# A change to a kernel

A Trainium2 kernel in raw Bass. Each change is traced through the code before it is run; then its result is given, and at the end why.

## The inputs

From the reference program:

~~~python
kernel_name = 'mk_flamingo_gated_d2_seqx_r2_78be30'
~~~

The reference program's inputs, by name, type and shape:

~~~text
x: float32 [8, 100, 512]
ctx_1024: float32 [8, 722, 512]
g_xattn: float32 [2]
g_ffn: float32 [2]
L0_xattn_wq_w: float32 [512, 512]
L0_xattn_wk_w: float32 [512, 512]
L0_xattn_wv_w: float32 [512, 512]
L0_xattn_dense_w: float32 [512, 512]
L0_xattn_wq_b: float32 [512]
L0_xattn_wk_b: float32 [512]
L0_xattn_wv_b: float32 [512]
L0_xattn_dense_b: float32 [512]
L0_ffn_w_gate: float32 [2048, 512]
L0_ffn_w_up: float32 [2048, 512]
L0_ffn_w_down: float32 [512, 2048]
L1_xattn_Wq: float32 [512, 512]
L1_xattn_bq: float32 [512]
L1_xattn_Wk: float32 [512, 512]
L1_xattn_bk: float32 [512]
L1_xattn_Wv: float32 [512, 512]
L1_xattn_bv: float32 [512]
L1_xattn_Wo: float32 [512, 512]
L1_xattn_bo: float32 [512]
L1_xattn_w1: float32 [64, 3]
L1_xattn_b1: float32 [64]
L1_xattn_w2: float32 [64, 64]
L1_xattn_b2: float32 [64]
L1_xattn_w3: float32 [1, 64]
L1_xattn_b3: float32 [1]
L1_ffn_gate_w: float32 [8, 512]
L1_ffn_w_gate: float32 [8, 2048, 512]
L1_ffn_w_up: float32 [8, 2048, 512]
L1_ffn_w_down: float32 [8, 512, 2048]
~~~

## The kernel

This version passes the check below. Parts that the changes do not touch are left out, as marked.

~~~python
from contextlib import ExitStack
import concourse.bass as bass
from concourse import mybir
F32 = mybir.dt.float32
F32R = mybir.dt.float32r
BF16 = mybir.dt.bfloat16
ALU = mybir.AluOpType
ACT = mybir.ActivationFunctionType
AX = mybir.AxisListType.X
P = 128
NB, NQ, D = 8, 100, 512
NK = 722
NH, DH = 16, 32
DC = D // P
HPC = P // DH
KC = (NK + P - 1) // P
# ... lines 17 to 21 left out
BANK = 512
INNER = 2048
NE = 8
CAP = NQ // NE * 2
# ... lines 26 to 30 left out
FREE = 1
# ... lines 32 to 34 left out
def one(ap, i):
    return ap[:, bass.ds(i, 1)]
# ... lines 37 to 40 left out
class Mem:
# ... lines 42 to 48 left out
    def sb(self, name, shape, dt=F32):
        return self.ctx.enter_context(self.nc.sbuf_tensor(f"{self.tag}_{name}", shape, dt))
    def ps(self, name, shape, dt=F32):
        return self.ctx.enter_context(self.nc.psum_tensor(f"{self.tag}_{name}", shape, dt))
# ... lines 53 to 65 left out
        self.before, self.n, self.base = self.n, 0, 0
# ... lines 67 to 70 left out
def setup_stage(nc, S, x, g_xattn, g_ffn, following):
    with ExitStack() as ctx:
# ... lines 73 to 75 left out
        with nc.Block() as block:
            @block.sync
            def _(sp):
                sp.dma_start(gates[:, 0:2], spread(g_xattn, P)).then_inc(x_in, 16)
                sp.dma_start(gates[:, 2:4], spread(g_ffn, P)).then_inc(x_in, 16)
                sp.dma_start(S.X[0:NQ], x.rearrange("b q d -> q b d")).then_inc(x_in, 16)
# ... lines 82 to 84 left out
            def _(pool):
                nc.gpsimd.memset(S.ident[:], 0.0).then_inc(ident_zero, 1)
# ... lines 87 to 91 left out
            def _(dve):
                dve.wait_ge(ident_done, 1)
                nc.vector.tensor_copy(S.identb[:], S.ident[:]).then_inc(gates_done, 1)
            @block.scalar
            def _(act):
                act.wait_ge(x_in, 48)
                nc.scalar.activation(S.tanh_g[:], gates[:], ACT.Tanh).then_inc(gates_done, 1)
def attention_stage(nc, S, layer, ctx_dram, wq, bq, wk, bk, wv, bv, wo, bo, mlp=None, following=()):
    L1 = mlp is not None
    tag = f"at{layer}"
    with ExitStack() as ctx:
        m = Mem(nc, ctx, tag)
        sb, ps, sem = m.sb, m.ps, m.sem
# ... lines 105 to 134 left out
        if L1:
            w1, b1, w2, b2, w3, b3 = mlp
# ... lines 137 to 151 left out
        tb = ps("tb", [P, 2, BANK])
        ob = ps("ob", [P, BANK])
# ... lines 154 to 158 left out
        small_in, ctx_in, dve_own = (sem(n) for n in ("small_in", "ctx_in", "dve_own"))
        var_ready, std_ready, pre_done = (sem(n) for n in ("var_ready", "std_ready", "pre_done"))
# ... lines 161 to 193 left out
        with nc.Block() as block:
            @block.sync
            def _(sp):
# ... lines 197 to 203 left out
                if L1:
# ... lines 205 to 208 left out
                    sp.dma_start(b2_col[:], b2.rearrange("(d a) -> d a", a=1), allow_slow_non_contiguous=True).then_inc(small_in, 16)
# ... lines 210 to 213 left out
                for half in range(2):
                    sp.wait_ge(q_out, DC * (half + 1))
                    for b in range(QB):
                        sp.dma_start(q_dram[half * QB + b].rearrange("p (c q) -> p c q", c=DC), Q_half[half][:, b]).then_inc(q_stored, 16)
                sp.wait_ge(q_stored, 16 * NB)
                def load_queries(b):
                    sp.dma_start(QT[:].rearrange("p c q -> p (c q)"), q_dram[bass.ds(b, 1)].rearrange("a p n -> p (a n)")).then_inc(q_in, 16)
# ... lines 221 to 224 left out
                with sp.Fori(0, NB - 1) as b:
                    sp.wait_ge(front_mm, b * NF + KC)
# ... lines 227 to 232 left out
            def _(pe):
                pe.sem_inc(pT_mm1, FREE)
                pe.sem_inc(pv_mm, FREE)
                pe.sem_inc(xnT_mm, 2 * FREE)
# ... lines 237 to 249 left out
                with pe.Fori(0, NB // 2) as b2:
                    for r in range(2):
                        pe.wait_ge(xn_ready, b2 * 2 + r + 1)
                        pe.wait_ge(xnT_ready, FREE + b2 * 2 + max(r - 1, 0))
# ... lines 254 to 257 left out
                if L1:
                    pe.wait_ge(small_in, 16 * NSMALL)
                    nc.tensor.transpose(mb[0:DM, 0:DM], w2_nat[:], S.ident[0:DM, 0:DM]).then_inc(w2_mm, 1)
                pe.wait_ge(wT_copied, DC)
                pe.wait_ge(xnT_ready, FREE + NB)
                for g in range(QG):
# ... lines 264 to 267 left out
                    half, o = g // DC, g % DC
# ... lines 269 to 276 left out
                def front(b, g, part, first=False):
# ... lines 278 to 289 left out
                    else:
                        if g == KC and part == 0:
                            pe.wait_ge(front_out, b * NF + KC)
                        o, half = (g - KC) // 2, (g - KC) % 2
# ... lines 294 to 299 left out
                def batch(b, final):
                    def next_front(step):
                        if not final:
                            for g, part in FRONT.get(step, ()):
                                front(b + 1, g, part)
# ... lines 305 to 326 left out
                    def transpose_probs(h):
                        pe.wait_ge(exp_done, b * NH + h + 1)
                        for half, mm in enumerate((pT_mm0, pT_mm1)):
                            if h == 0:
                                pe.wait_ge(v_act if half == 0 else v_dve, b * 3 + 3)
                            else:
                                pe.wait_ge(pT_act if half == 0 else pT_dve, FREE + b * NH + h)
# ... lines 334 to 349 left out
                    def transpose_rdenom():
                        pe.wait_ge(rd_ready, b + 1)
                        nc.tensor.transpose(mb[0:NH, 0:NQ], rdenom[0:NQ, :], S.ident[0:NQ, 0:NQ]).then_inc(rdT_mm, 1)
# ... lines 353 to 417 left out
            def _(act):
                act.sem_inc(pT_act, FREE)
                act.sem_inc(xnT_ready, FREE)
                if L1:
                    act.sem_inc(square_act, FREE)
                    act.sem_inc(square_dve, FREE)
                def weights_out(n, wT):
                    for i in range(DC):
                        act.wait_ge(wT_mm, DC * n + i + 1)
                        nc.scalar.copy(wT[:, i, :], wide[:, i, :]).then_inc(wT_copied if n in (0, 3) else whigh_ready, 1)
                weights_out(0, wqT)
                act.wait_ge(var_ready, 1)
                nc.scalar.activation(std[0:NQ, :], std[0:NQ, :], ACT.Sqrt).then_inc(std_ready, 1)
                with act.Fori(0, NB // 2) as b2:
                    for r in range(2):
                        act.wait_ge(xnT_mm, 2 * FREE + b2 * 2 + r + 1)
                        nc.scalar.copy(xnT.rearrange("p c (b r q) -> p b r c q", r=2, q=NQ)[:, bass.ds(b2, 1), r],
                                       tb[:, r, 0:DC * NQ].rearrange("p (a c q) -> p a c q", a=1, c=DC)).then_inc(xnT_ready, 1)
# ... lines 436 to 438 left out
                def front(b, g, first=False):
# ... lines 440 to 446 left out
                    else:
                        o, half = (g - KC) // 2, (g - KC) % 2
                        nc.scalar.activation(KT[:, 0, o, half * KHALF:(half + 1) * KHALF], bank[:, 0:KHALF], ACT.Identity,
                                             bias=bias_k[:, o:o + 1], accum_out=ksum[:, o, half:half + 1]).then_inc(high_done, 1)
                def batch(b, final):
                    def next_front(step):
                        if not final:
                            for g in front_units(step):
                                front(b + 1, g)
                    def values_out(j):
                        act.wait_ge(v_mm, b * KC + j + 1)
                        nc.scalar.copy(V[0:sizes[j], j, :], tb[0:sizes[j], j % 2, :]).then_inc(v_act, 1)
# ... lines 459 to 516 left out
            def _(pool):
# ... lines 518 to 530 left out
                nc.gpsimd.affine_select(out=head_rows[:], in_=head_rows[:], compare_op=ALU.is_ge, fill=0.0, base=0,
                                        pattern=[[1, D]], channel_multiplier=-DH).then_inc(rows_own, 1)
                pool.wait_ge(rows_own, 2)
                nc.gpsimd.affine_select(out=head_rows[:], in_=head_rows[:], compare_op=ALU.is_ge, fill=0.0, base=DH - 1,
                                        pattern=[[-1, D]], channel_multiplier=DH).then_inc(rows_own, 1)
                pool.wait_ge(xn_ready, NB)
                pool.wait_ge(pre_done, 1)
                nc.gpsimd.tensor_tensor(S.X[0:NQ], S.X[0:NQ], bias_o[0:NQ, :].unsqueeze(1).broadcast_to([NQ, NB, D]), ALU.add).then_inc(bias_added, 1)
            @block.vector
            def _(dve):
                dve.sem_inc(pT_dve, FREE)
                dve.sem_inc(x_done, FREE)
# ... lines 543 to 549 left out
                nc.vector.tensor_scalar(std[0:NQ, :], mean_var[0:NQ, :, 1], LN_EPS, None, ALU.add).then_inc(var_ready, 1)
                dve.wait_ge(std_ready, 1)
                link(nc.vector.reciprocal(rstd[0:NQ, :], std[0:NQ, :]))
                with dve.Fori(0, NB // 2) as b2:
                    for r in range(2):
                        b = b2 * 2 + r
                        dve.wait_ge(xnT_mm, b2 * 2 + r + 1)
                        nc.vector.tensor_scalar(xn[0:NQ, r, :].unsqueeze(1), one(S.X[0:NQ], b), one(mean_var[0:NQ], b)[:, :, 0:1].rearrange("p a c -> p (a c)"),
                                                one(rstd[0:NQ], b), ALU.subtract, ALU.mult).then_inc(xn_ready, 1)
# ... lines 559 to 565 left out
                for g in range(QG):
                    half, o = g // DC, g % DC
# ... lines 568 to 570 left out
                    if g == DC:
                        last = nc.vector.tensor_scalar(bias_o[:], bias_o[:], S.tanh_g[:, layer:layer + 1], None, ALU.mult)
# ... lines 573 to 583 left out
                def front(b, g):
                    dve.wait_ge(high_done, b * NF + g + 1)
                    bank = wide[:, g % 4, :]
                    if g < KC:
# ... lines 588 to 590 left out
                    else:
                        o, half = (g - KC) // 2, (g - KC) % 2
                        k = slice(half * KHALF, (half + 1) * KHALF)
                        nc.vector.scalar_tensor_tensor(out=KT[:, 1, o, k], in0=bank[:, 0:KHALF], scalar=bias_k[:, o:o + 1],
                                                       in1=KT[:, 0, o, k].bitcast(F32), op0=ALU.add, op1=ALU.subtract).then_inc(front_out, 1)
                        r = g - KC - 1
# ... lines 597 to 605 left out
                def batch(b, final):
                    def next_front(step):
                        if not final:
                            for g in front_units(step):
                                front(b + 1, g)
                    def values_out(j):
                        dve.wait_ge(v_mm, b * KC + j + 1)
                        nc.vector.tensor_copy(V[0:sizes[j], j, :], tb[0:sizes[j], j % 2, :]).then_inc(v_dve, 1)
                    def probsT_out(h):
                        dve.wait_ge(pT_mm1, FREE + b * NH + h + 1)
                        nc.vector.tensor_scalar(probsT[:, h % 2, HALVES[0]:KC, :], tb[:, 1, 0:HALVES[1] * NQ].rearrange("p (j q) -> p j q", j=HALVES[1]),
# ... lines 617 to 627 left out
                    if not L1:
                        for h in range(NH + LAG + 1):
                            if h == NH + 3:
                                spread_out()
                            if h == 2:
                                for j in range(1, KC, 2):
                                    values_out(j)
                            if h < NH:
                                dve.wait_ge(score_mm, b * NH + h + 1)
                                nc.vector.tensor_reduce(neg_max[0:NQ, h:h + 1].unsqueeze(2), wide[0:NQ, 2 * (h % 2):2 * (h % 2) + 2, 0:KHALF],
# ... lines 638 to 644 left out
                            if h < NH + 3:
                                next_front(h - NH)
                    else:
# ... lines 648 to 651 left out
                        for h in range(NH + 1):
# ... lines 653 to 658 left out
                                dve.wait_ge(score_out, b * NH + h)
                                nc.vector.tensor_scalar(neg_max[0:NQ, h - 1:h], maxs[0:NQ, h - 1:h], -1.0, None, ALU.mult).then_inc(max_ready, 1)
                            if h % 2 == 0 and h >= 2:
                                square(h - 2)
                            if h == 3:
                                link(nc.vector.tensor_reduce(ksum1[:], ksum[:], axis=AX, op=ALU.add))
                                link(nc.vector.tensor_tensor(qk4[:].unsqueeze(1), one(qsum[:], b), ksum1[:].unsqueeze(1), ALU.mult))
# ... lines 666 to 672 stand in the diff
                        link(nc.vector.reciprocal(denom1[0:NQ, :], denom1[0:NQ, :]))
# ... lines 674 to 684 stand in the diff
                        for h in range(NH):
                            if h == NH - 2:
                                invert_denom()
                            probsT_out(h)
                            if h == NH - 1:
                                rdenT_out()
                            next_front(h - 1)
                        spread_out()
                    dve.wait_ge(pv_mm, FREE + b + 1)
                    link(nc.vector.tensor_tensor(OT[:], ob[:, 0:DC * NQ].rearrange("p (c q) -> p c q", c=DC), OT[:], ALU.mult))
                    nc.vector.tensor_tensor(OT[:], OT[:], bias_v[:].unsqueeze(2).broadcast_to([P, DC, NQ]), ALU.add).then_inc(ot_ready, 1)
                    if L1:
                        next_front(NH - 1)
                        next_front(NH)
                    else:
                        next_front(3)
                    dve.wait_ge(y_mm, b + 1)
                    dve.wait_ge(bias_added, 1)
                    xb = one(S.X[0:NQ], b)
                    nc.vector.scalar_tensor_tensor(out=xb, in0=ob[0:NQ, :].unsqueeze(1), scalar=S.tanh_g[0:NQ, layer:layer + 1], in1=xb,
                                                   op0=ALU.mult, op1=ALU.add).then_inc(x_done, 1)
                    if not L1:
                        next_front(4)
# ... lines 708 to 710 left out
                if L1:
                    dve.wait_ge(q_out, QG)
                    for half in range(2):
                        last = nc.vector.tensor_reduce(qsum[:, half * QB:(half + 1) * QB], Q_half[half], axis=AX, op=ALU.add)
# ... lines 715 to 717 left out
                with dve.Fori(0, NB - 1) as b:
# ... lines 719 to 722 left out
class State:
# ... lines 724 to 727 left out
    def place(self, n):
        return self.room[:, n * DC * D:(n + 1) * DC * D].rearrange("p (o i) -> p o i", o=DC)
def square(w):
    return w.rearrange("(o p) i -> p o i", p=P)
def start_state(nc, ctx):
    S = State()
    m = Mem(nc, ctx, "all")
    S.X = m.sb("x", [P, NB, D])
    S.ident = m.sb("ident", [P, P])
    S.identb = m.sb("identb", [P, P], BF16)
    S.ones = m.sb("ones", [P, P])
    S.room = m.sb("room", [P, NH * NK])
    S.room_in = [m.sem(f"room_in{n}") for n in range(3)]
    S.loads = [0, 0, 0]
    S.tanh_g = m.sb("tanh_g", [P, 4])
    return S
def quantised_stage(nc, S, w_gate, w_up, w_down, following):
    with ExitStack() as ctx:
        m = Mem(nc, ctx, "ffn0")
        sb, ps, sem = m.sb, m.ps, m.sem
        RB = INNER // P
        PIECE = 4 * D
        w_f = [S.room[:, 0:RB * D], sb("w_odd", [P, RB * D])]
        w_f.append(w_f[0])
        tern = sb("tern", [P, 2, RB * D], BF16)
        gateT = sb("gateT", [P, DC, INNER], BF16)
        upT = sb("upT", [P, DC, INNER], BF16)
        downT = sb("downT", [P, RB, D], BF16)
# ... lines 756 to 759 left out
        xn, xq = sb("xn", [P, D]), sb("xq", [P, D], BF16)
# ... lines 761 to 763 left out
        sg, hid, hz = sb("sg", [P, 2, BANK]), sb("hid", [P, INNER]), sb("hz", [P, INNER])
# ... lines 765 to 768 left out
        tbank = [ps(f"tbank{i}", [P, 2 * BANK], BF16) for i in range(2)]
        gu = ps("gu", [P, 4, BANK])
        ob = ps("ob", [P, BANK])
        mb = ps("mb", [P, BANK])
        gate_in = list(S.loads)
        w_in = [sem(f"w_in{i}") for i in range(3)]
        (abs_done, part_sum, sum_mm, tern_ready, wT_mm, wT_act, wT_dve, dve_own, var_ready, std_ready) = (sem(n) for n in (
            "abs_done", "part_sum", "sum_mm", "tern_ready", "wT_mm", "wT_act", "wT_dve", "dve_own", "var_ready", "std_ready"))
# ... lines 777 to 785 left out
        with nc.Block() as block:
            @block.sync
            def _(sp):
                sp.dma_start(S.place(3), square(w_gate[3 * D:4 * D])).then_inc(w_in[0], 16)
                sp.dma_start(w_f[1][:].rearrange("p (o i) -> p o i", i=D), w_up.rearrange("(o p) i -> p o i", p=P)).then_inc(w_in[1], 16)
# ... lines 791 to 849 left out
            def _(act):
                act.sem_inc(hqT_out, FREE)
                def weights_out(n, k):
                    act.wait_ge(wT_mm, NT * n + k + 1)
                    nc.scalar.copy(matrix_part(n, k), tbank[k % 2][:]).then_inc(wT_act, 1)
# ... lines 855 to 869 left out
                act.wait_ge(var_ready, 1)
                nc.scalar.activation(std[0:NQ, :], std[0:NQ, :], ACT.Sqrt).then_inc(std_ready, 1)
                def hidden(b):
                    act.wait_ge(xqT_mm, b + 1)
                    nc.scalar.copy(xqT[:], tbank[0][:, 0:DC * P].rearrange("p (c k) -> p c k", c=DC)[:, :, 0:NQ]).then_inc(xqT_ready, 1)
# ... lines 875 to 879 left out
                def down(b):
                    for half in range(2):
                        act.wait_ge(hqT_mm, 2 * b + half + 1)
                        if half == 0:
                            act.wait_ge(y_mm, FREE + b)
                        nc.scalar.copy(hqT[:, 8 * half:8 * half + 8, :], tbank[half][:, 0:8 * NQ].rearrange("p (k q) -> p k q", k=8)).then_inc(hqT_out, 1)
# ... lines 886 to 891 left out
            def _(dve):
                dve.sem_inc(x_done, FREE)
                dve.sem_inc(y_mm, FREE)
                dve.sem_inc(h_part, FREE)
# ... lines 896 to 921 left out
                nc.vector.tensor_scalar(std[0:NQ, :], mean_var[0:NQ, :, 1], LN_EPS, None, ALU.add).then_inc(var_ready, 1)
                dve.wait_ge(std_ready, 1)
# ... lines 924 to 928 left out
                def quantise_rows(b):
                    link(nc.vector.tensor_scalar(xn[0:NQ, :].unsqueeze(1), one(S.X[0:NQ], b),
                                                 one(mean_var[0:NQ], b)[:, :, 0:1].rearrange("p a c -> p (a c)"),
                                                 one(rstd[0:NQ], b), ALU.subtract, ALU.mult))
# ... lines 933 to 937 left out
                def hidden_part(b, n):
                    dve.wait_ge(step_ready, b + 1)
                    dve.wait_ge(silu_done, b * NPC + n + 1)
                    nc.vector.scalar_tensor_tensor(out=hid[0:NQ, n * BANK:(n + 1) * BANK], in0=gu[0:NQ, 2 * (n % 2) + 1, :],
                                                   scalar=gu_step[0:NQ, 1:2], in1=sg[0:NQ, n % 2, :], op0=ALU.mult, op1=ALU.mult).then_inc(h_part, 1)
                def batch(b, left):
# ... lines 944 to 952 left out
                    link(nc.vector.tensor_scalar(y_step[0:NQ, :], h_step[0:NQ, :], w_step[0:NQ, 2:3], S.tanh_g[0:NQ, 2:3], ALU.mult, ALU.mult))
# ... lines 954 to 960 left out
                    xb = one(S.X[0:NQ], b)
                    nc.vector.scalar_tensor_tensor(out=xb, in0=ob[0:NQ, :].unsqueeze(1), scalar=y_step[0:NQ, :], in1=xb,
# ... lines 963 to 970 left out
                with dve.Fori(0, NB - 2) as b:
# ... lines 972 to 976 left out
def mixture_stages(nc, S, gate_w, w_gate, w_up, w_down, out):
    with ExitStack() as ctx:
        m = Mem(nc, ctx, "moe")
        xinT = m.sb("xinT", [P, DC, NE, NB, CAP])
        scatter = m.sb("scatter", [2 * HALF, NB, 2, NQ])
        W = ExpertWeights(m, S, w_gate, w_up, w_down)
        routing_stage(nc, S, gate_w, xinT, scatter, W)
        yT = m.sb("yT", [P, DC, NB, NE, CAP])
        experts_stage(nc, S, W, xinT, yT)
        combine_stage(nc, S, scatter, yT, out)
HALF = NE // 2 * CAP // 2
# ... lines 988 to 991 left out
class ExpertWeights:
    def __init__(self, m, S, w_gate, w_up, w_down):
        self.w_gate, self.w_up, self.w_down = w_gate, w_up, w_down
        size = LOAD * D
        self.places = [S.room[:, n * size:(n + 1) * size] for n in range(NSLOT - 1)] + [m.sb("w_last", [P, size])[:]]
        self.w_in = [m.sem(f"w_in{i}") for i in range(NSLOT)]
    def down_source(self, row):
        return self.w_down.rearrange("e (o p) i -> p (e o) i", p=P)[:, bass.ds(row, 1), :]
    def load(self, sp, e, n, row=None):
        if n < 2 * IB // LOAD:
            w, k = (self.w_gate, self.w_up)[n % 2], LOAD
            src = w[bass.ds(e, 1)].rearrange("a (o p) i -> p (a o) i", p=P)[:, (n // 2) * LOAD:(n // 2 + 1) * LOAD, :]
        else:
            src, k = self.down_source(e * DC + n - 2 * IB // LOAD if row is None else row), 1
        sp.dma_start(self.places[n % NSLOT].rearrange("p (o i) -> p o i", o=k), src).then_inc(self.w_in[n % NSLOT], 16)
def routing_stage(nc, S, gate_w, xinT, scatter, W):
    PAIRS = NB * NE
    with ExitStack() as ctx:
        m = Mem(nc, ctx, "route")
        sb, ps, sem = m.sb, m.ps, m.sem
# ... lines 1012 to 1019 stand in the diff
        affT, work = sb("affT", [PAIRS, NQ]), sb("work", [PAIRS, NQ])
        best = sb("best", [PAIRS, 3, 8])
        maskT = sb("maskT", [PAIRS, NQ])
        mask, rank = sb("mask", [P, PAIRS]), sb("rank", [P, PAIRS])
        upto = sb("upto", [P, NQ])
# ... lines 1025 to 1039 stand in the diff
                sp.dma_start(gw[:], gate_w).then_inc(gw_in, 16)
                for n in range(NSLOT):
                    W.load(sp, 0, n)
            @block.gpsimd
            def _(pool):
                nc.gpsimd.memset(upto[:], 1.0).then_inc(pool_own, 1)
                pool.wait_ge(pool_own, 1)
                nc.gpsimd.affine_select(out=upto[:], in_=upto[:], compare_op=ALU.is_ge, fill=0.0, base=0,
                                        pattern=[[1, NQ]], channel_multiplier=-1).then_inc(pool_own, 1)
                nc.gpsimd.iota(slot[:], [[1, CAP]], base=1, channel_multiplier=0,
# ... lines 1050 to 1070 stand in the diff
                pe.wait_ge(mask_ready, 1)
                nc.tensor.transpose(lb[0:NQ, 0:PAIRS], maskT[:], S.ident[0:PAIRS, 0:PAIRS]).then_inc(mask_mm, 1)
# ... lines 1073 to 1110 stand in the diff
                for b in range(NB):
                    last = nc.vector.bn_aggr(mean_var[0:NQ, b, :], stats[0:NQ, b, :])
                link(last)
# ... lines 1114 to 1128 stand in the diff
                dve.wait_ge(exp_done, 1)
                link(nc.vector.tensor_reduce(total[0:NQ, :], logits[0:NQ], axis=AX, op=ALU.add))
                link(nc.vector.reciprocal(total[0:NQ, :], total[0:NQ, :]))
                nc.vector.tensor_tensor(aff[0:NQ, :].rearrange("p (b e) -> p b e", b=NB), logits[0:NQ],
                                        total[0:NQ, :].unsqueeze(2).broadcast_to([NQ, NB, NE]), ALU.mult).then_inc(aff_ready, 1)
                dve.wait_ge(affT_mm, 1)
                nc.vector.tensor_copy(affT[:], rb[0:PAIRS, 0:NQ])
                link(nc.vector.tensor_copy(work[:], rb[0:PAIRS, 0:NQ]))
                for k in range(CAP // 8):
                    link(nc.vector.max(best[:, k, :], work[:]))
                    link(nc.vector.match_replace(work[:], best[:, k, :], work[:], -1.0))
                nc.vector.tensor_scalar(maskT[:], work[:], 0.0, None, ALU.is_lt).then_inc(mask_ready, 1)
                dve.wait_ge(mask_mm, 1)
                nc.vector.tensor_copy(mask[0:NQ, :], lb[0:NQ, 0:PAIRS]).then_inc(mask_out, 1)
                dve.wait_ge(rank_mm, 1)
                dve.wait_ge(mask_out, 1)
                link(nc.vector.tensor_tensor(rank[0:NQ, :], rb[0:NQ, 0:PAIRS], mask[0:NQ, :], ALU.mult))
                hot = onehot[0:NQ].rearrange("p b (e s) -> p (b e) s", e=NE)
                link(nc.vector.tensor_tensor(hot, rank[0:NQ, :].unsqueeze(2).broadcast_to([NQ, PAIRS, CAP]),
# ... lines 1148 to 1164 stand in the diff
    with ExitStack() as ctx:
        m = Mem(nc, ctx, "exp")
        sb, ps, sem = m.sb, m.ps, m.sem
        w_nat = W.places
        wT = sb("wT", [P, 4, BANK])
        xe = sb("xe", [P, DC, SLOTS])
        sg = sb("sg", [P, 2, SLOTS])
        hT = sb("hT", [P, IB, SLOTS])
        tb = ps("tb", [P, 4, BANK])
        hb = ps("hb", [P, 2, BANK])
        yb = ps("yb", [P, 2, BANK])
# ... lines 1176 to 1183 left out
        with nc.Block() as block:
            @block.sync
            def _(sp):
                with sp.Fori(0, NE - 1) as e:
# ... lines 1188 to 1196 left out
                for n in range(NSLOT, NL):
                    sp.wait_ge(t_mm, (NE - 1) * NGRP + last_group(n - NSLOT) + 1)
                    W.load(sp, NE - 1, n)
            @block.tensor
            def _(pe):
                pe.sem_inc(h_mm, FREE)
                with pe.Fori(0, NE) as e:
                    def transposes(u):
                        for g in (2 * u, 2 * u + 1):
# ... lines 1206 to 1209 left out
                            for t in range(4):
                                if g < 2 * IB:
                                    at = (u % LOAD) * D + t * P
                                else:
                                    at = ((g - 2 * IB) % 4) * 4 * P + t * P
                                last = nc.tensor.transpose(tb[:, g % 4, t * P:(t + 1) * P], w_nat[n % NSLOT][:, at:at + P], S.ident[:])
# ... lines 1216 to 1248 left out
            def weights_out(eng, copy, e, g, done):
                eng.wait_ge(t_mm, e * NGRP + g + 1)
                copy(wT[:, g % 4, :], tb[:, g % 4, :]).then_inc(done, 1)
            @block.scalar
            def _(act):
                act.sem_inc(wT_act, FREE)
                with act.Fori(0, NE) as e:
                    for u in range(NU + 1):
                        if u < NU:
                            weights_out(act, nc.scalar.copy, e, 2 * u, wT_act)
# ... lines 1259 to 1264 left out
            def _(dve):
                dve.sem_inc(wT_dve, FREE)
                dve.sem_inc(h_ready, FREE)
                dve.sem_inc(y_out, FREE)
                def take_tokens(e):
                    nc.vector.tensor_copy(xe[:].rearrange("p c (a n) -> p c a n", a=1),
                                          xinT[:, :, bass.ds(e, 1)].rearrange("p c a b s -> p c a (b s)")).then_inc(xe_ready, 1)
                with dve.Fori(0, NE) as e:
                    dve.wait_ge(h_mm, FREE + e * IB)
                    take_tokens(e)
                    for u in range(NU + 1):
# ... lines 1276 to 1281 left out
                        if u > IB and (u - IB) % 2 == 0:
                            d = (u - IB) // 2 - 1
                            dve.wait_ge(y_mm, e * DC + d + 1)
                            nc.vector.tensor_copy(yT[:, d, :, bass.ds(e, 1), :],
                                                  yb[:, d % 2, 0:SLOTS].rearrange("p (b a s) -> p b a s", b=NB, a=1)).then_inc(y_out, 1)
def combine_stage(nc, S, scatter, yT, out):
    with ExitStack() as ctx:
# ... lines 1289 to 1317 stand in the diff
                act.sem_inc(out_done[0], 16 * FREE)
                act.sem_inc(out_done[1], 16 * FREE)
# ... lines 1320 to 1343 stand in the diff
        weights = lambda a: [square(w) for w in (a[0], a[2], a[4])]
        setup_stage(nc, S, x, g_xattn, g_ffn, weights(a0))
        attention_stage(nc, S, 0, ctx_1024, *a0, following=[square(f0[0][n * D:(n + 1) * D]) for n in range(3)])
        quantised_stage(nc, S, *f0, weights(a1))
        attention_stage(nc, S, 1, ctx_1024, *a1, mlp=mlp)
        mixture_stages(nc, S, *f1, out)
_A0 = ["L0_xattn_" + n for n in ("wq_w", "wq_b", "wk_w", "wk_b", "wv_w", "wv_b", "dense_w", "dense_b")]
_F0 = ["L0_ffn_" + n for n in ("w_gate", "w_up", "w_down")]
_A1 = ["L1_xattn_" + n for n in ("Wq", "bq", "Wk", "bk", "Wv", "bv", "Wo", "bo")]
_MLP = ["L1_xattn_" + n for n in ("w1", "b1", "w2", "b2", "w3", "b3")]
_F1 = ["L1_ffn_" + n for n in ("gate_w", "w_gate", "w_up", "w_down")]
def kernel(**inputs):
# ... lines 1356 to 1365 left out
    out = nc.dram_tensor("out_0_dram", (NB, NQ, D), F32, kind="ExternalOutput").ap()
# ... lines 1367 to 1369 left out
~~~

## The check

Each version is built for the chip and then run in the instruction-level simulator with its race detector on. The run must end, and the outputs must be finite and agree with the reference within bounds. A version can fail by a data race, a semaphore race, a deadlock, NaN or inf, wrong values, a read of memory that it has not written, or a refusal by the build. The simulator fills memory that was never written with NaN and refuses most reads of bytes that still belong to an earlier tile.

## Change 1, to the kernel above

~~~diff
--- before.py
+++ after.py
@@ -666,7 +666,7 @@
                                 link(nc.vector.tensor_tensor(qk_heads[:], qk4[:].unsqueeze(2).broadcast_to([P, DC, HPC]),
                                                              group[:].unsqueeze(1).broadcast_to([P, DC, HPC]), ALU.mult))
                             for j in V_AFTER.get(h, ()):
-                                if j % 2 == 1:
+                                if j % 2 == 1 and h < NH:
                                     values_out(j)
                         dve.wait_ge(square_act, FREE + (b + 1) * (NH // 2))
                         dve.wait_ge(square_dve, FREE + (b + 1) * (NH // 2))
@@ -674,11 +674,12 @@
                         link(nc.vector.tensor_tensor(sqsum[0:NQ, :], sqsum[0:NQ, :], denom1[0:NQ, :], ALU.mult))
                         link(nc.vector.tensor_tensor(sqsum[0:NQ, :], sqsum[0:NQ, :], denom1[0:NQ, :], ALU.mult))
                         nc.vector.tensor_scalar(varr[0:NQ, :], sqsum[0:NQ, :], -1.0 / NK, 1.0 / (NK - 1), ALU.add, ALU.mult).then_inc(stat_ready, 1)
+                        values_out(KC - 1)
                         next_front(-3)
-                        next_front(-2)
                         dve.wait_ge(t_mm, b + 1)
                         link(nc.vector.tensor_scalar(log_t[0:NQ, :], mb[0:NQ, 0:NH], b3_all[0:NQ, :], LOG_T_MIN, ALU.add, ALU.max))
                         nc.vector.tensor_scalar(log_t[0:NQ, :], log_t[0:NQ, :], LOG_T_MAX, None, ALU.min).then_inc(clip_ready, 1)
+                        next_front(-2)
                         dve.wait_ge(inv_ready, b + 1)
                         link(nc.vector.tensor_scalar(ratio[0:NQ, :], inv_t[0:NQ, :], 0.5 * float(DH) ** 0.5, None, ALU.mult))
                         nc.vector.tensor_tensor(bias2[0:NQ, :], neg_max[0:NQ, :], ratio[0:NQ, :], ALU.mult).then_inc(ratio_ready, 1)
@@ -1012,8 +1013,8 @@
         gw, gwT = sb("gw", [NE, D]), sb("gwT", [P, DC, NE])
         stats, mean_var = sb("stats", [P, NB, 6]), sb("mean_var", [P, NB, 2])
         std, rstd = sb("std", [P, NB]), sb("rstd", [P, NB])
-        xs = sb("xs", [P, D])
-        xT = sb("xT", [P, DC, NQ])
+        xs = sb("xs", [P, 2, D])
+        xT = sb("xT", [P, 2, DC, NQ])
         logits = sb("logits", [P, NB, NE])
         top, total = sb("top", [P, NB]), sb("total", [P, NB])
         aff = sb("aff", [P, PAIRS])
@@ -1025,15 +1026,17 @@
         slot = sb("slot", [P, CAP])
         onehot = sb("onehot", [P, NB, NE * CAP])
         gated = sb("gated", [P, NB, NE * CAP])
-        hot_b, gated_b = sb("hot_b", [P, NE * CAP]), sb("gated_b", [P, NE * CAP])
-        tb, lb, rb, gb = (ps(n, [P, BANK]) for n in ("tb", "lb", "rb", "gb"))
-        xb_ps = ps("xb_ps", [P, 2, BANK])
+        hot_b, gated_b = sb("hot_b", [P, 2, NE * CAP]), sb("gated_b", [P, 2, NE * CAP])
+        tb = ps("tb", [P, 2, BANK])
+        lb, rb, gb0 = (ps(n, [P, BANK]) for n in ("lb", "rb", "gb"))
+        gb = [gb0, rb]
+        xb_ps = [ps("xb_ps", [P, 2, BANK]), tb]
         (gw_in, gwT_mm, gwT_ready, xs_ready, xT_mm, xT_ready, logit_mm, logit_out, sub_done, exp_done, aff_ready, affT_mm,
-         mask_ready, mask_mm, mask_out, rank_mm, hot_ready, batch_ready, gather_mm, gather_out, gatedT_mm, gatedT_out, dve_own,
+         mask_ready, mask_mm, mask_out, rank_mm, hot_ready, batch_ready, gather_mm, gather_dve, gather_act, gatedT_mm, gatedT_out, dve_own,
          pool_own, var_ready, std_ready) = (sem(n) for n in (
              "gw_in", "gwT_mm", "gwT_ready", "xs_ready", "xT_mm", "xT_ready", "logit_mm", "logit_out", "sub_done", "exp_done",
              "aff_ready", "affT_mm", "mask_ready", "mask_mm", "mask_out", "rank_mm", "hot_ready", "batch_ready", "gather_mm",
-             "gather_out", "gatedT_mm", "gatedT_out", "dve_own", "pool_own", "var_ready", "std_ready"))
+             "gather_dve", "gather_act", "gatedT_mm", "gatedT_out", "dve_own", "pool_own", "var_ready", "std_ready"))
         with nc.Block() as block:
             @block.sync
             def _(sp):
@@ -1050,21 +1053,23 @@
                                allow_small_or_imprecise_dtypes=True).then_inc(pool_own, 1)
             @block.tensor
             def _(pe):
-                pe.sem_inc(gatedT_mm, FREE)
+                pe.sem_inc(gatedT_mm, 2 * FREE)
                 pe.wait_ge(gw_in, 16)
                 for c in range(DC):
-                    last = nc.tensor.transpose(tb[:, c * NE:(c + 1) * NE], gw[:, c * P:(c + 1) * P], S.ident[0:NE, 0:NE])
+                    last = nc.tensor.transpose(rb[:, c * NE:(c + 1) * NE], gw[:, c * P:(c + 1) * P], S.ident[0:NE, 0:NE])
                 last.then_inc(gwT_mm, 1)
                 pe.wait_ge(gwT_ready, 1)
-                with pe.Fori(0, NB) as b:
-                    pe.wait_ge(xs_ready, b + 1)
-                    for c in range(DC):
-                        last = nc.tensor.transpose(tb[:, c * NQ:(c + 1) * NQ], xs[0:NQ, c * P:(c + 1) * P], S.ident[0:NQ, 0:NQ])
-                    last.then_inc(xT_mm, 1)
-                    pe.wait_ge(xT_ready, b + 1)
-                    pe.wait_ge(logit_out, FREE + b)
-                    for c in range(DC):
-                        last = nc.tensor.matmul(lb[0:NQ, 0:NE], xT[:, c, :], gwT[:, c, :], start=(c == 0), stop=(c == DC - 1))
+                with pe.Fori(0, NB // 2) as b2:
+                    for r in range(2):
+                        pe.wait_ge(xs_ready, b2 * 2 + r + 1)
+                        for c in range(DC):
+                            last = nc.tensor.transpose(tb[:, r, c * NQ:(c + 1) * NQ], xs[0:NQ, r, c * P:(c + 1) * P], S.ident[0:NQ, 0:NQ])
+                        last.then_inc(xT_mm, 1)
+                    pe.wait_ge(logit_out, FREE + b2)
+                    for r in range(2):
+                        pe.wait_ge(xT_ready, b2 * 2 + r + 1)
+                        for c in range(DC):
+                            last = nc.tensor.matmul(lb[0:NQ, r * NE:(r + 1) * NE], xT[:, r, c, :], gwT[:, c, :], start=(c == 0), stop=(c == DC - 1))
                     last.then_inc(logit_mm, 1)
                 pe.wait_ge(aff_ready, 1)
                 nc.tensor.transpose(rb[0:PAIRS, 0:NQ], aff[0:NQ, :], S.ident[0:NQ, 0:NQ]).then_inc(affT_mm, 1)
@@ -1073,38 +1078,52 @@
                 pe.wait_ge(mask_out, 1)
                 pe.wait_ge(pool_own, 3)
                 nc.tensor.matmul(rb[0:NQ, 0:PAIRS], upto[0:NQ, :], mask[0:NQ, :], start=True, stop=True).then_inc(rank_mm, 1)
-                with pe.Fori(0, NB) as b:
-                    pe.wait_ge(batch_ready, b + 1)
-                    pe.wait_ge(gather_out, FREE + b)
-                    for c in range(DC):
-                        last = nc.tensor.matmul(xb_ps[:, c // 2, (c % 2) * NE * CAP:(c % 2 + 1) * NE * CAP], xs[0:NQ, c * P:(c + 1) * P],
-                                                hot_b[0:NQ, :], start=True, stop=True)
-                    last.then_inc(gather_mm, 1)
-                    pe.wait_ge(gatedT_out, FREE + b)
-                    for h in range(2):
-                        last = nc.tensor.transpose(gb[0:2 * HALF, h * NQ:(h + 1) * NQ], gated_b[0:NQ, h * 2 * HALF:(h + 1) * 2 * HALF],
-                                                   S.ident[0:NQ, 0:NQ])
-                    last.then_inc(gatedT_mm, 1)
+                with pe.Fori(0, NB // 2) as b2:
+                    for r in range(2):
+                        b = b2 * 2 + r
+                        pe.wait_ge(batch_ready, b + 1)
+                        pe.wait_ge(gather_dve, b + 1)
+                        pe.wait_ge(gather_act, b + 1)
+                        for c in range(DC):
+                            last = nc.tensor.matmul(xb_ps[r][:, c // 2, (c % 2) * NE * CAP:(c % 2 + 1) * NE * CAP], xs[0:NQ, r, c * P:(c + 1) * P],
+                                                    hot_b[0:NQ, r, :], start=True, stop=True)
+                        last.then_inc(gather_mm, 1)
+                        pe.wait_ge(gatedT_out, b + 1)
+                        for h in range(2):
+                            last = nc.tensor.transpose(gb[r][0:2 * HALF, h * NQ:(h + 1) * NQ],
+                                                       gated_b[0:NQ, r, h * 2 * HALF:(h + 1) * 2 * HALF], S.ident[0:NQ, 0:NQ])
+                        last.then_inc(gatedT_mm, 1)
+            def gather_half(copy, b, r, half):
+                for c in (2 * half, 2 * half + 1):
+                    last = copy(xinT[:, c, :, bass.ds(b, 1), :],
+                                xb_ps[r][:, half, (c % 2) * NE * CAP:(c % 2 + 1) * NE * CAP].rearrange("p (e a s) -> p e a s", e=NE, a=1))
+                return last
             @block.scalar
             def _(act):
-                act.sem_inc(gatedT_out, FREE)
+                act.sem_inc(gatedT_out, 2 * FREE)
+                act.sem_inc(gather_act, 2 * FREE)
                 act.wait_ge(var_ready, 1)
                 nc.scalar.activation(std[0:NQ, :], std[0:NQ, :], ACT.Sqrt).then_inc(std_ready, 1)
-                with act.Fori(0, NB) as b:
-                    act.wait_ge(xT_mm, b + 1)
-                    nc.scalar.copy(xT[:], tb[:, 0:DC * NQ].rearrange("p (c q) -> p c q", c=DC)).then_inc(xT_ready, 1)
+                with act.Fori(0, NB // 2) as b2:
+                    for r in range(2):
+                        act.wait_ge(xT_mm, b2 * 2 + r + 1)
+                        nc.scalar.copy(xT[:, r], tb[:, r, 0:DC * NQ].rearrange("p (c q) -> p c q", c=DC)).then_inc(xT_ready, 1)
                 act.wait_ge(sub_done, 1)
                 nc.scalar.activation(logits[0:NQ], logits[0:NQ], ACT.Exp).then_inc(exp_done, 1)
-                with act.Fori(0, NB) as b:
-                    act.wait_ge(gatedT_mm, FREE + b + 1)
-                    nc.scalar.copy(one(scatter[:], b), gb[0:2 * HALF, 0:2 * NQ].rearrange("p (a h q) -> p a h q", a=1, h=2)).then_inc(gatedT_out, 1)
+                with act.Fori(0, NB // 2) as b2:
+                    for r in range(2):
+                        b = b2 * 2 + r
+                        act.wait_ge(gather_mm, b + 1)
+                        gather_half(nc.scalar.copy, b, r, 1).then_inc(gather_act, 1)
+                        act.wait_ge(gatedT_mm, 2 * FREE + b + 1)
+                        nc.scalar.copy(one(scatter[:], b), gb[r][0:2 * HALF, 0:2 * NQ].rearrange("p (a h q) -> p a h q", a=1, h=2)).then_inc(gatedT_out, 1)
             @block.vector
             def _(dve):
                 dve.sem_inc(logit_out, FREE)
-                dve.sem_inc(gather_out, FREE)
+                dve.sem_inc(gather_dve, 2 * FREE)
                 link = Chain(dve, dve_own)
                 dve.wait_ge(gwT_mm, 1)
-                nc.vector.tensor_copy(gwT[:], tb[:, 0:DC * NE].rearrange("p (c e) -> p c e", c=DC)).then_inc(gwT_ready, 1)
+                nc.vector.tensor_copy(gwT[:], rb[:, 0:DC * NE].rearrange("p (c e) -> p c e", c=DC)).then_inc(gwT_ready, 1)
                 for b in range(NB):
                     last = nc.vector.bn_stats(stats[0:NQ, b, :], S.X[0:NQ, b, :])
                 link(last)
@@ -1114,15 +1133,16 @@
                 nc.vector.tensor_scalar(std[0:NQ, :], mean_var[0:NQ, :, 1], LN_EPS, None, ALU.add).then_inc(var_ready, 1)
                 dve.wait_ge(std_ready, 1)
                 link(nc.vector.reciprocal(rstd[0:NQ, :], std[0:NQ, :]))
-                def normalise(b):
-                    return nc.vector.tensor_scalar(xs[0:NQ, :].unsqueeze(1), one(S.X[0:NQ], b),
+                def normalise(b, r):
+                    return nc.vector.tensor_scalar(xs[0:NQ, r, :].unsqueeze(1), one(S.X[0:NQ], b),
                                                    one(mean_var[0:NQ], b)[:, :, 0:1].rearrange("p a c -> p (a c)"),
                                                    one(rstd[0:NQ], b), ALU.subtract, ALU.mult)
-                with dve.Fori(0, NB) as b:
-                    normalise(b).then_inc(xs_ready, 1)
-                    dve.wait_ge(logit_mm, b + 1)
-                    nc.vector.tensor_copy(one(logits[0:NQ], b), lb[0:NQ, 0:NE].unsqueeze(1)).then_inc(logit_out, 1)
-                dve.wait_ge(logit_out, FREE + NB)
+                with dve.Fori(0, NB // 2) as b2:
+                    for r in range(2):
+                        normalise(b2 * 2 + r, r).then_inc(xs_ready, 1)
+                    dve.wait_ge(logit_mm, b2 + 1)
+                    nc.vector.tensor_copy(logits[0:NQ, bass.ds(b2 * 2, 2), :], lb[0:NQ, 0:2 * NE].rearrange("p (r e) -> p r e", r=2)).then_inc(logit_out, 1)
+                dve.wait_ge(logit_out, FREE + NB // 2)
                 link(nc.vector.tensor_reduce(top[0:NQ, :], logits[0:NQ], axis=AX, op=ALU.max))
                 nc.vector.tensor_tensor(logits[0:NQ], logits[0:NQ], top[0:NQ, :].unsqueeze(2).broadcast_to([NQ, NB, NE]),
                                         ALU.subtract).then_inc(sub_done, 1)
@@ -1148,17 +1168,17 @@
                                              slot[0:NQ, :].unsqueeze(1).broadcast_to([NQ, PAIRS, CAP]), ALU.is_equal))
                 link(nc.vector.tensor_tensor(gated[0:NQ].rearrange("p b (e s) -> p (b e) s", e=NE), hot,
                                              aff[0:NQ, :].unsqueeze(2).broadcast_to([NQ, PAIRS, CAP]), ALU.mult))
-                with dve.Fori(0, NB) as b:
-                    dve.wait_ge(gatedT_mm, FREE + b)
-                    normalise(b)
-                    nc.vector.tensor_copy(hot_b[0:NQ, :].unsqueeze(1), one(onehot[0:NQ], b))
-                    nc.vector.tensor_copy(gated_b[0:NQ, :].unsqueeze(1), one(gated[0:NQ], b)).then_inc(batch_ready, 1)
-                    dve.wait_ge(gather_mm, b + 1)
-                    for c in range(DC):
-                        last = nc.vector.tensor_copy(xinT[:, c, :, bass.ds(b, 1), :],
-                                                     xb_ps[:, c // 2, (c % 2) * NE * CAP:(c % 2 + 1) * NE * CAP].rearrange(
-                                                         "p (e a s) -> p e a s", e=NE, a=1))
-                    last.then_inc(gather_out, 1)
+                with dve.Fori(0, NB // 2) as b2:
+                    for r in range(2):
+                        b = b2 * 2 + r
+                        dve.wait_ge(gatedT_mm, b + 1)
+                        normalise(b, r)
+                        nc.vector.tensor_copy(hot_b[0:NQ, r, :].unsqueeze(1), one(onehot[0:NQ], b))
+                        nc.vector.tensor_copy(gated_b[0:NQ, r, :].unsqueeze(1), one(gated[0:NQ], b)).then_inc(batch_ready, 1)
+                    for r in range(2):
+                        b = b2 * 2 + r
+                        dve.wait_ge(gather_mm, b + 1)
+                        gather_half(nc.vector.tensor_copy, b, r, 0).then_inc(gather_dve, 1)
 def experts_stage(nc, S, W, xinT, yT):
     NU = IB + IB // 2
     NGRP = 2 * NU
@@ -1289,29 +1309,32 @@
         m = Mem(nc, ctx, "comb")
         sb, ps, sem = m.sb, m.ps, m.sem
         K = 2 * HALF
-        y_b = sb("y_b", [P, DC, 2 * K])
-        scat_b = sb("scat_b", [K, 2, NQ])
-        y_nat = sb("y_nat", [K, 2, D])
+        y_b = sb("y_b", [P, 2, DC, 2 * K])
+        scat_b = sb("scat_b", [K, 2, 2, NQ])
+        y_nat = sb("y_nat", [K, 2, 2, D])
         res = sb("res", [P, 2, D])
-        tb = ps("tb", [P, 2, BANK])
-        ob = ps("ob", [P, BANK])
+        tb = ps("tb", [P, 2, 2, BANK])
+        ob = ps("ob", [P, 2, BANK])
         batch_ready, yT_mm, y_act, y_dve, o_mm, res_ready = (sem(n) for n in ("batch_ready", "yT_mm", "y_act", "y_dve", "o_mm", "res_ready"))
         out_done = [sem("out_done0"), sem("out_done1")]
         with nc.Block() as block:
             @block.vector
             def _(dve):
-                dve.sem_inc(res_ready, FREE)
+                dve.sem_inc(res_ready, 2 * FREE)
                 with dve.Fori(0, NB // 2) as b2:
                     for r in range(2):
                         b = b2 * 2 + r
-                        nc.vector.tensor_copy(y_b[:].rearrange("p c (a n) -> p c a n", a=1),
+                        nc.vector.tensor_copy(y_b[:, r].rearrange("p c (a n) -> p c a n", a=1),
                                               yT[:, :, bass.ds(b, 1)].rearrange("p c a e s -> p c a (e s)"))
-                        nc.vector.tensor_copy(scat_b[:].unsqueeze(1), one(scatter[:], b)).then_inc(batch_ready, 1)
+                        nc.vector.tensor_copy(scat_b[:, r].unsqueeze(1), one(scatter[:], b)).then_inc(batch_ready, 1)
+                    for r in range(2):
                         dve.wait_ge(yT_mm, b2 * 4 + 2 * r + 2)
-                        nc.vector.tensor_copy(y_nat[:, 1, :], tb[0:K, 1, :]).then_inc(y_dve, 1)
-                        dve.wait_ge(o_mm, b2 * 2 + r + 1)
+                        nc.vector.tensor_copy(y_nat[:, r, 1, :], tb[0:K, r, 1, :]).then_inc(y_dve, 1)
+                    for r in range(2):
+                        b = b2 * 2 + r
+                        dve.wait_ge(o_mm, b + 1)
                         dve.wait_ge(out_done[r], 16 * FREE + b2 * 16)
-                        nc.vector.scalar_tensor_tensor(out=res[0:NQ, r, :].unsqueeze(1), in0=ob[0:NQ, :].unsqueeze(1), scalar=S.tanh_g[0:NQ, 3:4],
+                        nc.vector.scalar_tensor_tensor(out=res[0:NQ, r, :].unsqueeze(1), in0=ob[0:NQ, r, :].unsqueeze(1), scalar=S.tanh_g[0:NQ, 3:4],
                                                        in1=one(S.X[0:NQ], b), op0=ALU.mult, op1=ALU.add).then_inc(res_ready, 1)
             @block.scalar
             def _(act):
@@ -1320,24 +1343,29 @@
                 with act.Fori(0, NB // 2) as b2:
                     for r in range(2):
                         act.wait_ge(yT_mm, b2 * 4 + 2 * r + 1)
-                        nc.scalar.copy(y_nat[:, 0, :], tb[0:K, 0, :]).then_inc(y_act, 1)
-                        act.wait_ge(res_ready, FREE + b2 * 2 + r + 1)
+                        nc.scalar.copy(y_nat[:, r, 0, :], tb[0:K, r, 0, :]).then_inc(y_act, 1)
+                    for r in range(2):
+                        act.wait_ge(res_ready, 2 * FREE + b2 * 2 + r + 1)
                         act.dma_start(out[bass.ds(b2 * 2 + r, 1)].rearrange("a q d -> q (a d)"), res[0:NQ, r, :]).then_inc(out_done[r], 16)
                 act.wait_ge(out_done[0], 16 * FREE + 16 * (NB // 2))
                 act.wait_ge(out_done[1], 16 * FREE + 16 * (NB // 2))
             @block.tensor
             def _(pe):
-                with pe.Fori(0, NB) as b:
-                    pe.wait_ge(batch_ready, b + 1)
-                    for h in range(2):
-                        for c in range(DC):
-                            last = nc.tensor.transpose(tb[0:K, h, c * P:(c + 1) * P], y_b[:, c, h * K:(h + 1) * K], S.ident[:])
-                        last.then_inc(yT_mm, 1)
-                    pe.wait_ge(y_act, b + 1)
-                    pe.wait_ge(res_ready, FREE + b)
-                    nc.tensor.matmul(ob[0:NQ, :], scat_b[:, 0, :], y_nat[:, 0, :], start=True, stop=False)
-                    pe.wait_ge(y_dve, b + 1)
-                    nc.tensor.matmul(ob[0:NQ, :], scat_b[:, 1, :], y_nat[:, 1, :], start=False, stop=True).then_inc(o_mm, 1)
+                with pe.Fori(0, NB // 2) as b2:
+                    for r in range(2):
+                        b = b2 * 2 + r
+                        pe.wait_ge(batch_ready, b + 1)
+                        for h in range(2):
+                            for c in range(DC):
+                                last = nc.tensor.transpose(tb[0:K, r, h, c * P:(c + 1) * P], y_b[:, r, c, h * K:(h + 1) * K], S.ident[:])
+                            last.then_inc(yT_mm, 1)
+                    for r in range(2):
+                        b = b2 * 2 + r
+                        pe.wait_ge(y_act, b + 1)
+                        pe.wait_ge(res_ready, b + 1)
+                        nc.tensor.matmul(ob[0:NQ, r, :], scat_b[:, r, 0, :], y_nat[:, r, 0, :], start=True, stop=False)
+                        pe.wait_ge(y_dve, b + 1)
+                        nc.tensor.matmul(ob[0:NQ, r, :], scat_b[:, r, 1, :], y_nat[:, r, 1, :], start=False, stop=True).then_inc(o_mm, 1)
 def flamingo(nc, x, ctx_1024, g_xattn, g_ffn, a0, f0, a1, mlp, f1, out):
     with ExitStack() as ctx:
         S = start_state(nc, ctx)
~~~

### Trace

1. The hunks, in order.
   - Attention, L1 DVE: odd `values_out(j)` only for `h < NH`. `values_out(KC - 1)` follows the `stat_ready` instruction. `next_front(-2)` moves behind the `clip_ready` instruction.
   - Routing allocations: `xs`, `xT`, `hot_b`, `gated_b` get two slots. `tb` becomes two banks, `gb = [gb0, rb]`, `xb_ps = [xb_ps, tb]`. `gather_out` splits into `gather_dve` and `gather_act`.
   - Routing PE: the gwT transpose goes to `rb`; the logit and gather loops run over pairs.
   - Routing ACT: two-slot `xT` copies, and gather half 1.
   - Routing DVE: paired normalise, one logits copy per pair, gather half 0.
   - Combine: `y_b`, `scat_b`, `y_nat`, `tb`, `ob` doubled; `res_ready` credit is 2.

2. Attention values. KC = 723-range/128 = 6, so `values_out(KC - 1)` is j = 5, waiting `v_mm >= b*6 + 6`. Is it taken exactly once per batch? That needs `V_AFTER` to hold odd j at key NH as {5} only. The table is left out. The `v_dve` count must be 3 per batch, as `pe.wait_ge(... v_dve, b * 3 + 3)` demands. The new guard `h < NH` fits that reading but does not prove it.

3. Can the later copy close a cycle? Before it DVE waits on `square_act` and `square_dve`. The printed consumer of `v_dve` is `transpose_probs(0)`, behind `exp_done`. The exponentials follow `bias2`, which DVE writes after this copy. So PE cannot be waiting there for something DVE must have had first. The PE lines for V are left out.

4. `next_front(-2)` now stands behind `dve.wait_ge(t_mm, b + 1)`. Could PE need its `front_out` before giving `t_mm`? The PE's batch order and the `FRONT` table are left out, so this remains a residual risk. In the other direction, DVE formerly ran this front before `t_mm`, so the ACT half it awaits (`high_done`) could not have needed `clip_ready`, and still does not. The front uses `wide`, not `mb` or `log_t`, so the clip operands are untouched.

5. Routing space. PSUM: `tb` 2, `lb` 1, `rb` 1, `gb` 1, `xb_ps` 2 = 7 banks of 8. SBUF growth is 2048 + 1600 + 768 + 768 bytes per partition, which is small. The variable list and the name list of the semaphores both read `gather_mm, gather_dve, gather_act, gatedT_mm`, so the unpacking agrees.

6. gwT in `rb`. PE writes `rb`, increments `gwT_mm`; DVE copies and increments `gwT_ready`; PE waits for 1 before proceeding. The next writer of `rb` is the affT transpose after `aff_ready`, far later on DVE.

7. Logit loop, b2 = 0. DVE writes xs slots 0 and 1 (`xs_ready` 1, 2), then waits `logit_mm >= 1`. PE transposes into `tb` bank 0 and bank 1; ACT reads bank 0 while PE writes bank 1, which are different banks. PE waits `logit_out >= 1` (credit), `xT_ready` 1 and 2, and writes `lb` columns 0:8 and 8:16. Does the second `start` spoil the first? By the Trainium skill's PSUM page, `first_mm` clears bits, not data, and the first group is finished, so its numbers stay. `logit_mm` sits on the last matmul and matmuls complete in program order.

8. b2 = 1: normalise overwrites xs after `logit_mm >= 1`, hence after all transposes of trip 0. PE overwrites `tb` having waited `xT_ready` 2. ACT overwrites `xT` slot 0 after `xT_mm >= 3`, a transpose issued behind trip 0's logit matmuls. `lb` is rewritten after `logit_out >= 2`. Last trip b2 = 3: batches 6 and 7; the final `logit_out` is 1 + 4 = 5, exactly `FREE + NB // 2`. The copy shape is [100, 2, 8] on both sides.

9. Gather loop, PE side. Credits are 2 on `gather_dve`, `gather_act`, `gatedT_out`. b = 0 needs 1, b = 1 needs 2: the credits. b = 2 needs 3: the first real increment, for batch 0, whose bank pair is reused. b = 7 needs 8 = 2 + 6, i.e. batch 5 done. The distances are exact for two slots.

10. DVE side: `gatedT_mm` starts at 2, and DVE waits `b + 1`; b = 2 needs 3, so batch 0's transposes, and the gather matmuls issued before them, are complete. Slot 0 of xs, hot_b and gated_b is free. ACT waits `2 * FREE + b + 1`: 3 for b = 0, matching the credit.

11. Is there a cycle? DVE posts batches 0 and 1; PE runs both on credits; DVE and ACT drain batch 0; PE's b = 2 then needs `gather_dve` 3, posted in DVE's first trip before batch 2 is prepared. Batch 3 needs `gatedT_mm` 4, given by PE's b = 1. No cycle.

12. Bank collisions in the gather. NE*CAP = 192; c = 0, 1 fill bank 0 to column 384, c = 2, 3 fill bank 1. DVE reads half 0, ACT reads half 1: different banks, as the PSUM page demands of two readers. PE meanwhile writes the other pair. For r = 1 the pair is `tb`, last read by ACT before `xT_ready` 8. `gb[1]` is `rb`; its rank values are read by DVE under `link` before the first `batch_ready`. ACT reading `gb0` while PE writes `rb` is clean.

13. Operands of `gather_half`: both sides are [128, 8, 1, 24]; DVE writes c 0-1 and ACT c 2-3 of `xinT`, so all four are filled and disjoint. Each increment is on the last copy of an in-order queue, and ScalarE may read PSUM.

14. Combine, b2 = 0. PSUM is 4 + 2 banks. DVE posts `batch_ready` 1, 2; PE posts `yT_mm` 1..4. ACT waits 1 and 3, DVE 2 and 4, each on its own bank. PE's b = 0 waits `y_act` 1, `res_ready` 1 (credit), `y_dve` 1. DVE then waits `o_mm` 1, `out_done[0]` 16 (credit), and writes res.

15. b2 = 1. y_b and scat_b are rewritten after `o_mm >= 2`. `tb` is rewritten after PE waited `y_act` 2 and `y_dve` 2. ACT rewrites y_nat after `yT_mm >= 5`, behind both old matmuls. `ob` slot 0 at b = 2 needs `res_ready` 3, the read of batch 0. ACT's store waits `2 + b + 1`. `out_done[0]` 32 means the first store landed; one store per semaphore is in flight, and the end value 16 + 64 = 80 matches four stores.

16. No printed line shows a fault. The riskiest new accesses are `rb` and `tb` serving as the second buffers, closed by the rank `link` and by `pe.wait_ge(xT_ready, b2 * 2 + r + 1)`. What stays open is the attention hunk: a deadlock if PE needs step -2 fronts before `t_mm`, or if `V_AFTER` differs from the guard. The forecast is a pass.

Verdict before the run: it passes the check (chance of passing: 84 in 100).

### Result

The version passed the check.

## Why change 1 passed

A near version failed with a data race:

~~~text
PsumBankConflict: PSUM bank conflict (core 0): Activation READ(route_gb) and the earlier PE WRITE(route_gb) both use PSUM bank 4, partitions 0-31, and nothing orders them: the earlier instruction is PE instruction #8943 and engine Activation is only synchronized with PE instructions through #8937.
Prior Instruction I-6288 :  PE Matmult out=[dt.float32@route_gb_set+356:[[512, 96], [1, 100]]] in=[dt.float32@all_ident_set:[[128, 100], [1, 100]], dt.float32@route_gated_b_set+288:[[384, 100], [1, 96]]] start_tensor_calc=True stop_tensor_calc=True is_transpose=True tile_size=(128, 128) tile_position=(0, 0)  update:S[route_gatedT_mm]++1
[cut]
~~~

From that version to this one (the hunks that bear on the fault; 4 others are left out):

~~~diff
--- before.py
+++ after.py
@@ -1029,7 +1029,7 @@
         hot_b, gated_b = sb("hot_b", [P, 2, NE * CAP]), sb("gated_b", [P, 2, NE * CAP])
         tb = ps("tb", [P, 2, BANK])
-        lb, rb, gb = (ps(n, [P, BANK]) for n in ("lb", "rb", "gb"))
+        lb, rb, gb0 = (ps(n, [P, BANK]) for n in ("lb", "rb", "gb"))
+        gb = [gb0, rb]
         xb_ps = [ps("xb_ps", [P, 2, BANK]), tb]
-        GB = BANK // 2
         (gw_in, gwT_mm, gwT_ready, xs_ready, xT_mm, xT_ready, logit_mm, logit_out, sub_done, exp_done, aff_ready, affT_mm,
          mask_ready, mask_mm, mask_out, rank_mm, hot_ready, batch_ready, gather_mm, gather_dve, gather_act, gatedT_mm, gatedT_out, dve_own,
@@ -1091,5 +1091,5 @@
                         pe.wait_ge(gatedT_out, b + 1)
                         for h in range(2):
-                            last = nc.tensor.transpose(gb[0:2 * HALF, r * GB + h * NQ:r * GB + (h + 1) * NQ],
+                            last = nc.tensor.transpose(gb[r][0:2 * HALF, h * NQ:(h + 1) * NQ],
                                                        gated_b[0:NQ, r, h * 2 * HALF:(h + 1) * 2 * HALF], S.ident[0:NQ, 0:NQ])
                         last.then_inc(gatedT_mm, 1)
@@ -1117,5 +1117,5 @@
                         gather_half(nc.scalar.copy, b, r, 1).then_inc(gather_act, 1)
                         act.wait_ge(gatedT_mm, 2 * FREE + b + 1)
-                        nc.scalar.copy(one(scatter[:], b), gb[0:2 * HALF, r * GB:r * GB + 2 * NQ].rearrange("p (a h q) -> p a h q", a=1, h=2)).then_inc(gatedT_out, 1)
+                        nc.scalar.copy(one(scatter[:], b), gb[r][0:2 * HALF, 0:2 * NQ].rearrange("p (a h q) -> p a h q", a=1, h=2)).then_inc(gatedT_out, 1)
             @block.vector
             def _(dve):
~~~

The easiest place to break is the gated transpose, where PE now runs a batch ahead of ACT. The credit `act.sem_inc(gatedT_out, 2 * FREE)` lets PE transpose batch b+1 while ACT copies batch b. Nothing orders those two accesses, so they must use different banks. `gb = [gb0, rb]`, indexed by `gb[r]`, ensures that.

The near version had the same credit but one bank, split by columns at `r * GB`, with GB = 256. The PE write in its message starts at element 356 = 256 + 100, so it is r = 1, h = 1. ACT had seen PE only through #8937. The six instructions to #8943 fit four gather matmuls and two transposes, so the read is likely ACT's copy of the r = 0 half; the cut text does not show it. Disjoint columns do not help: the Trainium skill's PSUM page makes the conflict one of bank and 32-partition quadrant, and the message counts the same way.

Reuse of one bank is two batches apart. For b = 2, PE's `pe.wait_ge(gatedT_out, b + 1)` needs 3, which is ACT's copy of batch 0. The earlier use of `rb`, the rank product, is read under `link` before any `batch_ready`.

On a chip. No chip run of this version is shown, and a pass in the simulator leaves that open.

The trace in hindsight. The forecast was right. Step 12 decided it: "ACT reading gb0 while PE writes rb is clean" is exactly what the near version lacked, and step 9 has the two-slot credits right. Step 2 is false in "KC = 723-range/128": NK is 722, and (722 + 127) // 128 = 849 // 128 = 6. Steps 2, 3 and 4 rest on left-out lines: `V_AFTER`, the PE's value and front order, the exponentials. The pass settles the doubts of steps 2 to 4 for the simulator: no hang from moving `next_front(-2)`, and no wrong `v_dve` count showed.

To carry over. When a credit is raised so that PE may write one slot while ACT or DVE reads the other, check that the two PSUM slots are in different banks (or different quadrants), since column halves of one bank still conflict.
